# A change to a kernel

A Trainium2 kernel in raw Bass. Each change is traced through the code before it is run; then its result is given, and at the end why.

## The inputs

From the reference program:

~~~python
kernel_name = 'mk_decoder_preln_d2_seqx_r8_7fca3c'
~~~

The reference program's inputs, by name, type and shape:

~~~text
x: float32 [4, 256, 128]
ctx_1024: float32 [4, 256, 128]
mask_BxS2_ik0: int32 [4, 256]
L0_attn_wq: float32 [128, 128]
L0_attn_wk: float32 [128, 128]
L0_attn_wv: float32 [128, 128]
L0_xattn_Wq: float32 [128, 128]
L0_xattn_Wk: float32 [128, 128]
L0_xattn_Wv: float32 [128, 128]
L0_xattn_Wo: float32 [128, 128]
L0_xattn_W_bias: float32 [256, 256]
L0_ffn_w_gate: float32 [8, 128]
L0_ffn_w_in: float32 [8, 512, 128]
L0_ffn_w_out: float32 [8, 128, 512]
L1_attn_Wq: float32 [128, 128]
L1_attn_bq: float32 [128]
L1_attn_Wk: float32 [128, 128]
L1_attn_bk: float32 [128]
L1_attn_Wv: float32 [128, 128]
L1_attn_bv: float32 [128]
L1_attn_Wo: float32 [128, 128]
L1_attn_bo: float32 [128]
L1_xattn_WQ: float32 [128, 128]
L1_xattn_WK: float32 [128, 128]
L1_xattn_WV: float32 [128, 128]
L1_xattn_WO: float32 [128, 128]
L1_ffn_Wg: float32 [4, 128, 4]
L1_ffn_bg: float32 [4, 4]
L1_ffn_W1: float32 [4, 128, 512]
L1_ffn_b1: float32 [4, 512]
L1_ffn_W2: float32 [4, 512, 128]
L1_ffn_b2: float32 [4, 128]
~~~

## The kernel

This version passes the check below. Parts that the changes do not touch are left out, as marked.

~~~python
import concourse.bass as bass
from concourse import mybir
from contextlib import ExitStack
B, T, D = 4, 256, 128
H, DH = 16, 8
P = 128
NT = B * T // P
TPB = T // P
HALF = B * T // 2
HPG = 4
G = H // HPG
QUAD = P // HPG
MAXROW = 3 * DH
E0, F0 = 8, 512
E1, F1, R1 = 4, 512, 4
FC = F1 // P
FIRST_BANKS = (6, 7, 4, 5)
LATE_BANKS = (2, 3, 7, 2)
LN_EPS, Z_EPS = 1e-5, 1e-6
class OwnOrder:
    def __init__(self, engine, semaphore):
        self.engine, self.semaphore, self.base, self.n = engine, semaphore, 0, 0
    def mark(self, instruction):
        instruction.then_inc(self.semaphore, 1)
        self.n += 1
    def wait(self):
        self.engine.wait_ge(self.semaphore, self.base + self.n)
    def step(self, instruction):
        self.mark(instruction)
        self.wait()
    def loop(self, i, per):
        self.outer, self.per = self.base + self.n, per
# ... lines 33 to 36 left out
def decoder_kernel(nc, w, out):
    f32, f32r, bf16 = mybir.dt.float32, mybir.dt.float32r, mybir.dt.bfloat16
    ALU, ACT, AX = mybir.AluOpType, mybir.ActivationFunctionType, mybir.AxisListType
    ds = bass.ds
    ctx = ExitStack()
    with ctx:
        def sb(name, shape, dt=f32):
            return ctx.enter_context(nc.sbuf_tensor(name, shape, dt))
        def sem(name):
            return ctx.enter_context(nc.semaphore(name))
        x = sb("x", [P, NT, D])
        ident = sb("ident", [P, P])
        later = sb("later", [P, TPB, P])
        masked = sb("masked", [P, 2, TPB + 1, P])
        one_row = sb("one_row", [P, 1])
# ... lines 52 to 78 left out
        early = ExitStack()
        def sb_early(name, shape, dt=f32):
            return early.enter_context(nc.sbuf_tensor(name, shape, dt))
# ... lines 82 to 89 left out
        v_tok = sb_early("v_tok", [P, NT, D])
        ctx_max = sb_early("ctx_max", [P, TPB, D])
        early.close()
        w1hi = sb("w1hi", [P, E1, F1], f32r)
# ... lines 94 to 101 stand in the diff
        vare = sb("vare", [P, NT])
        xn = sb("xn", [P, NT, D])
# ... lines 104 to 106 left out
        ps = ctx.enter_context(nc.psum_tensor("ps", [P, 8, 512], f32))
# ... lines 108 to 116 left out
        qk = sb("qk", [P, G, 2, T], f32r)
        km = bigr[:, 4096:8192].rearrange("p (h t) -> p h t", h=H)
# ... lines 119 to 140 left out
        cwb = big[:, 2048:6144].rearrange("p (u n) -> p u n", u=8)
# ... lines 142 to 145 left out
        oN = sb("oN", [P, TPB, D])
        odif = sb("odif", [P, TPB, D])
        vmean = sb("vmean", [P, B, D])
        mxq = sb("mxq", [P, 2, 2 * TPB, 32])
        sumq = sb("sumq", [P, 2, 2 * TPB, 32])
        lg = sb("lg", [P, NT * E0])
        rank = sb("rank", [P, NT * E0])
        selh = sb("selh", [P, NT * E0])
        lsel = sb("lsel", [P, NT * E0])
# ... lines 155 to 165 stand in the diff
                S[name] = sem(name)
            return S[name]
        LAYERS = ("at0", "xa0", "ff0", "at1", "xa1", "ff1")
        def ln(L, each):
            return each * LAYERS.index(L)
        block = ctx.enter_context(nc.Block())
        def wait(engine, semaphore, value):
            if not isinstance(value, int) or value > 0:
                engine.wait_ge(semaphore, value)
        AFT_SLOT = 2
        QUERY_SLOTS = {10: (1, 0), 14: (1, 1), 2: (0, 2), 6: (0, 3)}
        QUERIES_OUT = {11: (1, 0), 15: (1, 1), 3: (0, 2), 7: (0, 3)}
        KEY_SLOTS = {7: (1, 0), 8: (1, 1), 15: (1, 2), 0: (0, 3)}
# ... lines 179 to 184 stand in the diff
                return b + ahead, g
            return None
        def pipelined(slot, beside={}, early={}):
# ... lines 188 to 199 left out
        def _(sp):
            def load(name, dst, src):
                sp.dma_start(dst, src).then_inc(s("ld_" + name), 16)
# ... lines 203 to 220 left out
            load("xa1", later[:, :, :], w["later"])
            load("xa1", mask_i[:, :], w["mask"])
            load("ff1", wg1[:, :, :], w["wg1"])
            load("ff1", bg1[:, :, :], w["bg1"].partition_broadcast(P))
# ... lines 225 to 231 stand in the diff
                load("ff0", dst[:, e, :, :], w[src][:, e, :, :])
# ... lines 233 to 240 stand in the diff
                    for j in range(HPG):
                        rows = slice(QUAD * j, QUAD * j + QUAD)
                        sp.dma_start(km[rows, HPG * g + j, :].bitcast(f32), qk[rows, g, 1, :].bitcast(f32)
                                     ).then_inc(s(L + "_km%d" % g), 16)
                    between(n)
            sp.wait_ge(s("const"), 6)
            padded_keys("at0", lambda n: expert_weights(n - G) if G <= n < G + E0 else None)
            sp.wait_ge(s("we_pe"), E0)
# ... lines 249 to 254 stand in the diff
                sp.wait_ge(s("final"), hf + 1)
                sp.dma_start(rows[:, n, :], x[:, n, :]).then_inc(s("stored"), 16)
            sp.wait_ge(s("stored"), 32)
        @block.gpsimd
        def _(pool):
            own = OwnOrder(pool, s("pool_own"))
            pool.sem_inc(s("ff1_pad"), 2)
# ... lines 262 to 265 left out
            pool.memset(km[:, :, :].bitcast(f32), 0.0).then_inc(s("const"), 1)
            pool.wait_ge(s("const"), 5)
            pool.memset(vaug[:, :, :, DH:DH + 1], 1.0).then_inc(s("const"), 1)
            pool.wait_ge(s("const"), 6)
            def rstds(L, hf):
                n = slice(4 * hf, 4 * hf + 4)
                pool.wait_ge(s("ln_mv"), ln(L, NT) + 4 * hf + 4)
                own.step(pool.tensor_scalar(vare[:, n], mv[:, n, 1], LN_EPS, None, ALU.add))
                pool.tensor_tensor(rstd[:, n], vare[:, n], halfs[:, n], ALU.pow).then_inc(s("ln_rstd"), 1)
            def head_values(L, vals, b, g):
                pool.wait_ge(s(L + "_pv"), G * b + g + 1)
                pool.tensor_copy(vaug[:, :, HPG * g:HPG * g + HPG, 0:DH],
                                 vals[:, ds(TPB * b, TPB), HPG * DH * g:HPG * DH * (g + 1)]
                                 .rearrange("p k (h d) -> p k h d", d=DH)).then_inc(s(L + "_vaug"), 1)
            for hf in range(2):
                rstds("at0", hf)
            pool.wait_ge(s("ld_sel"), 32)
            pool.tensor_copy(selr[:, :, :, :, :], sel).then_inc(s("sel_r"), 1)
            for n, a in enumerate((1, 0)):
# ... lines 285 to 290 stand in the diff
                                   ALU.subtract).then_inc(s("at0_lo1"), 1)
            pool.wait_ge(s("at0_vev"), 1)
            for g in range(G):
                head_values("at0", v_tok, 0, g)
            pool.wait_ge(s("ld_rope"), 16)
            for n, a in enumerate((1, 0)):
# ... lines 297 to 301 left out
                own.wait()
                pool.tensor_tensor(rot1[1][:, a, :], rot1[1][:, a, :], rot2[1][:, a, :], ALU.add).then_inc(s("at0_sum1"), 1)
            for n, a in enumerate((1, 0)):
                pool.wait_ge(s("at0_hi"), 4 + n + 1)
                pool.tensor_tensor(qlo[:, a, HALF:2 * HALF], rot1[1][:, a, :], qhi[:, a, HALF:2 * HALF].bitcast(f32),
                                   ALU.subtract).then_inc(s("at0_lo1"), 1)
            def context_differences(k):
                pool.wait_ge(s("ctx_mx"), 1)
                pool.tensor_tensor(ek[:, k, :, :], ek[:, k, :, :],
                                   ctx_max[:, k:k + 1, :].broadcast_to([P, B, D]), ALU.subtract).then_inc(s("ctx_kd"), 1)
            pool.wait_ge(s("at0_vev"), 2)
            for b in range(1, B):
                for g in range(G):
# ... lines 315 to 317 left out
                    if b == 2 and g == 0:
                        pool.wait_ge(s("ld_l0"), 64)
                        pool.tensor_tensor(expbT[:, :, :], wbiasT[:, :, :], wbiasT[:, :, :], ALU.subtract
# ... lines 321 to 330 stand in the diff
                pool.wait_ge(s("xa0_rec"), hf + 1)
                pool.wait_ge(s("xa0_dne"), 2 * hf + 2)
                pool.tensor_tensor(ratio[:, c], ratio[:, c], weights[:, c], ALU.mult).then_inc(s("xa0_rat"), 1)
# ... lines 334 to 358 left out
            pool.wait_ge(s("ln_xn"), ln("at1", NT) + NT)
            pool.tensor_tensor(x[:, :, :], x[:, :, :], bo1[:, :].unsqueeze(1).broadcast_to([P, NT, D]), ALU.add
# ... lines 361 to 366 stand in the diff
                pool.affine_select(blocks, blocks, [[0, TPB], [1, P]], ALU.is_ge, 0.0, base=0, channel_multiplier=-1
# ... lines 368 to 381 left out
            def round_(r):
                for u in range(2 * E1):
                    U, hf = 2 * E1 * r + u, u // E1
                    c = slice(hf * HALF, hf * HALF + HALF)
                    pool.wait_ge(s("ff1_cmb"), 2 + U + 1)
                    pool.wait_ge(s("ff1_pad"), 2 + U)
                    pool.tensor_tensor(cur[:, c], cur[:, c], yw[:, u % 2, :], ALU.add).then_inc(s("ff1_pad"), 1)
# ... lines 389 to 391 left out
        def _(act):
            for L in ("at0", "xa1"):
# ... lines 394 to 400 stand in the diff
            def evacuate_xnT(L, hf, bank=None):
                act.wait_ge(s("ln_xT"), ln(L, 2) + hf + 1)
                act.activation(xnT[:, hf * HALF:hf * HALF + HALF], ps[:, bank or 6 + hf, :], ACT.Copy
                               ).then_inc(s("ln_xnT"), 1)
            def context(n, bank):
# ... lines 406 to 408 left out
                act.activation(v1_tok[:, n, :], ps[:, bank, 2 * D:3 * D], ACT.Copy).then_inc(s("ctx_ev"), 1)
            def self_values(hf, bank):
                act.wait_ge(s("at0_v"), hf + 1)
                act.activation(v_tok[:, 4 * hf:4 * hf + 4, :], ps[:, bank, :].rearrange("p (n d) -> p n d", d=D),
                               ACT.Copy).then_inc(s("at0_vev"), 1)
            def raw_projection(n):
                k = (2, 3, 0, 1)[n]
                act.wait_ge(s("at0_qk"), 4 + n + 1)
                act.activation((rot1[1], rot2[1])[k % 2][:, k // 2, :], ps[:, LATE_BANKS[n], :], ACT.Copy
                               ).then_inc(s("at0_raw"), 1)
            def rotated(ready, a, cols, source):
# ... lines 420 to 426 stand in the diff
            def evacuate_queries(L, b, g):
                act.wait_ge(s(L + "_qst"), G * (b - 1) + g + 1)
                act.activation(qk[:, g, 0, :], ps[:, 6, 0:T], ACT.Identity, bias=one_row[:, :]
# ... lines 430 to 437 stand in the diff
            context(1, 5)
            evacuate_xnT("at0", 0)
# ... lines 440 to 451 left out
            def late_values():
# ... lines 453 to 466 left out
            def attention(L, causal, early={}):
                def slot(k, b):
                    if queries := stacked(QUERIES_OUT, k, b):
                        evacuate_queries(L, *queries)
                    if keys := stacked(KEYS_OUT, k, b):
                        evacuate_keys(L, *keys)
                    if b == B and not causal and k == AFT_SLOT + 1:
                        evacuate_aft_sums(0)
                    if not causal and b == 2 and k == 3:
                        context_keys()
                    if not causal and b == 2 and k == 14:
                        context_bias()
                    if head := lagging(k, b, 7):
                        bb, h = head
                        act.wait_ge(s(L + "_s"), H * bb + h + 1)
                        if h % HPG == 0:
                            act.wait_ge(s(L + "_pv"), G + G * bb + h // HPG - 1)
                        c = slice(P if causal else 0, TPB * T)
                        act.activation(prob[:, h % 8, c], ps[:, 2 + h % 2, c], ACT.Exp, scale=DH ** -0.5
                                       ).then_inc(s(L + "_exp"), 1)
                    if k in (1, 9) and b >= 1:
                        gg = k // 8
                        act.wait_ge(s(L + "_pv"), G + G * (b - 1) + 2 * gg + 2)
                        act.activation(oT[:, 2 * gg:2 * gg + 2, :], ps[:, 4, :].rearrange("p (g t) -> p g t", g=2),
                                       ACT.Copy).then_inc(s(L + "_oT"), 1)
                    if causal and k == 14 and b >= 1:
                        act.wait_ge(s(L + "_onT"), b)
                        act.activation(oNT[:, :, :], ps[:, 7, 0:TPB * P].rearrange("p (t n) -> p t n", t=TPB),
                                       ACT.Copy).then_inc(s(L + "_onTev"), 1)
                pipelined(slot, {9: lambda: evacuate_xnT("ff1", 0, 1)} if causal else {}, early)
            attention("at0", False, {0: lambda: raw_projection(0), 1: lambda: raw_projection(1),
                                     2: lambda: raw_projection(2), 4: lambda: raw_projection(3), 6: late_values,
                                     9: lambda: context(4, 7), 11: lambda: context(5, 7), 12: rotated_late,
                                     13: lambda: context(6, 7), 15: lambda: context(7, 7)})
            evacuate_aft_sums(1)
            for hf in range(2):
# ... lines 503 to 506 left out
            for k in range(2):
                act.wait_ge(s("we_pe"), 4 * (k + 1))
                act.activation(we0[:, 4 * k:4 * k + 4, :], ps[:, 4 + k, :].rearrange("p (e d) -> p e d", d=D),
                               ACT.Copy).then_inc(s("we_ev"), 1)
            for hf in range(2):
                evacuate_xnT("ff0", hf)
            for hf in range(2):
                act.wait_ge(s("ctx_k1"), hf + 1)
                act.activation(k1hi[:, hf * HALF:hf * HALF + HALF], ps[:, 6 + hf, :], ACT.Copy).then_inc(s("ctx_hi"), 1)
# ... lines 516 to 591 left out
            def rounded_queries(hf, bank):
                act.wait_ge(s("xa1_q"), hf + 1)
                act.activation(qhi[:, 0, hf * HALF:hf * HALF + HALF], ps[:, bank, :], ACT.Copy).then_inc(s("xa1_hi"), 1)
            evacuate_xnT("xa1", 0, 6)
# ... lines 596 to 604 stand in the diff
                    act.wait_ge(s("ff1_up"), n + 1)
                    if c == 0:
                        act.wait_ge(s("ff1_dn"), U + 1)
                    act.activation(ghi[:, u % 2, c, :], ps[:, c, :], ACT.Gelu_apprx_tanh, bias=b1[:, u % E1, c:c + 1])
                    act.activation(ps[:, c, :], ps[:, c, :], ACT.Gelu_apprx_tanh,
                                   bias=b1[:, u % E1, c:c + 1]).then_inc(s("ff1_gel"), 1)
            def gate_tanh(Hf):
                act.wait_ge(s("ff1_dif"), Hf + 1)
# ... lines 613 to 619 stand in the diff
                    if u == 3:
                        gate_rows(H0 + 1, 1)
# ... lines 622 to 628 stand in the diff
                    if u == 5 and not last:
# ... lines 630 to 639 stand in the diff
        @block.vector
        def _(dve):
            own = OwnOrder(dve, s("dve_own"))
            v = nc.vector
            for L in ("at0", "xa1"):
                dve.sem_inc(s(L + "_red"), 2)
                dve.sem_inc(s(L + "_mrg"), 1)
                dve.sem_inc(s(L + "_on"), 1)
                dve.sem_inc(s(L + "_res"), TPB)
            dve.sem_inc(s("ff1_glo"), 4)
            dve.sem_inc(s("ff1_cmb"), 2)
            def ln_stats(L, hf):
                tiles = range(4 * hf, 4 * hf + 4)
                own.wait()
# ... lines 654 to 683 left out
            def context_maxima():
                dve.wait_ge(s("ctx_ev"), NT)
# ... lines 686 to 695 left out
            def reciprocal_weights(hf):
# ... lines 697 to 702 stand in the diff
                    if b == B and k == AFT_SLOT:
# ... lines 704 to 711 left out
                    if b < B:
# ... lines 713 to 715 left out
                        if causal:
                            dve.wait_ge(s(L + "_red"), H * b + k + 1)
                            for t in range(TPB):
                                at, n = place(t) * T, (t + 1) * P
# ... lines 720 to 729 left out
                    if k % HPG == 1 and (group := lagging(k, b, 5)):
                        bb, g = group[0], group[1] // HPG
                        dve.wait_ge(s(L + "_t"), G * bb + g + 1)
                        v.tensor_tensor(qk[:, g, 0, :], qk[:, g, 0, :].bitcast(f32), ps[:, 5, 0:T],
                                        ALU.subtract if causal else ALU.add).then_inc(s(L + "_mrg"), 1)
# ... lines 735 to 737 left out
                    if causal and k == 15 and p >= 0:
                        dve.wait_ge(s(L + "_wo"), p + 1)
                        xb = x[:, ds(TPB * p, TPB), :]
                        v.tensor_tensor(xb, xb, ps[:, 7, 0:TPB * D].rearrange("p (t d) -> p t d", t=TPB), ALU.add
                                        ).then_inc(s(L + "_res"), TPB)
# ... lines 743 to 758 stand in the diff
                            on.then_inc(s(L + "_on"), 1)
# ... lines 760 to 768 stand in the diff
            ln_normalise("xa0", 1)
            for hf in range(2):
                c = slice(hf * HALF, hf * HALF + HALF)
# ... lines 772 to 904 left out
            def queries_rest(hf, bank):
                c = slice(hf * HALF, hf * HALF + HALF)
                dve.wait_ge(s("xa1_hi"), hf + 1)
# ... lines 908 to 916 stand in the diff
            ln_normalise("xa1", 0)
            queries_rest(0, 0)
            cur = xnT
            def split_cur(hf):
                c = slice(hf * HALF, hf * HALF + HALF)
                own.step(v.tensor_copy(xhi[:, c], cur[:, c]))
                v.tensor_tensor(xlo[:, c], cur[:, c], xhi[:, c].bitcast(f32), ALU.subtract).then_inc(s("ff1_xs"), 1)
            def gate_a(Hf, r, bank=7):
                dve.wait_ge(s("ff1_lg"), Hf + 1)
# ... lines 926 to 928 left out
            def first_gates():
                dve.wait_ge(s("ln_xnT"), ln("ff1", 2) + 1)
                split_cur(0)
                gate_a(0, 0, 6)
            attention("xa1", True, "ff1", {12: first_gates},
                      {1: lambda: ln_normalise("xa1", 1), 6: lambda: queries_rest(1, 7), 8: constants})
# ... lines 935 to 945 stand in the diff
                    dve.wait_ge(s("ff1_gel"), n + 1)
                    if c == 0:
# ... lines 948 to 956 stand in the diff
            def add_experts(hf):
                dve.wait_ge(s("fin_T"), hf + 1)
                xb = x[:, 4 * hf:4 * hf + 4, :]
                v.tensor_tensor(xb, xb, ps[:, hf, :].rearrange("p (n d) -> p n d", d=D), ALU.add).then_inc(s("final"), 1)
            def round_(r, last):
                U0, H0 = 2 * E1 * r, 2 * r
                for u in range(2 * E1):
                    if u == 1:
                        dve.wait_ge(s("ff1_pad"), U0 + 2)
                        split_cur(1)
                    if u == 5 and not last:
                        dve.wait_ge(s("ff1_pad"), U0 + 2 + E1)
# ... lines 969 to 973 left out
                    if u == 5 and not last:
# ... lines 975 to 981 stand in the diff
                        gate_a(H0 + 2, r + 1)
            ln_stats("ff1", 1)
            gate_b(0)
# ... lines 985 to 991 stand in the diff
                own.end(R1 - 1)
            round_(R1 - 1, True)
            add_experts(1)
        @block.tensor
        def _(pe):
            for L in ("at0", "xa1"):
                pe.sem_inc(s(L + "_pv"), G)
            pe.sem_inc(s("ff1_dn"), 2)
            def transpose_xn(L, hf, bank=None):
                for i in range(4):
                    n = 4 * hf + i
                    pe.wait_ge(s("ln_xn"), ln(L, NT) + n + 1)
# ... lines 1004 to 1025 left out
            pe.wait_ge(s("ln_xnT"), ln("at0", 2) + 1)
# ... lines 1027 to 1033 left out
            def attention(L, causal, k_hi, k_lo, batch_ready, before_first, aft_sums=None, beside={}, early={}):
                sides = ((qhi[:, 0, :], qlo[:, 0, :]), (k_hi, k_lo))
                def stack_side(b, g, side, bank, half, rows):
                    c, o = slice(b * T, b * T + T), ps[:, bank, half * T:half * T + T]
                    pe.matmul(o, selr[rows, side, g, 0, :], sides[side][0][rows, c], start=True, stop=False)
                    return pe.matmul(o, selr[rows, side, g, 1, :], sides[side][1][rows, c], start=False, stop=True)
                def first_stacks():
                    pe.wait_ge(*batch_ready[0])
                    for g in range(G):
                        rows = slice(QUAD * g, QUAD * g + QUAD)
                        stack_side(0, g, 0, FIRST_BANKS[g], 0, rows)
                        stack_side(0, g, 1, FIRST_BANKS[g], 1, rows).then_inc(s(L + "_stk"), 1)
                def stack_queries(b, g):
                    if g % 2 == 0:
                        pe.wait_ge(s(L + "_kev"), 2 * (b - 1) + g // 2 + 1)
                    else:
                        pe.wait_ge(s(L + "_qev"), G * (b - 1) + g)
                    stack_side(b, g, 0, 6, 0, slice(0, P)).then_inc(s(L + "_qst"), 1)
                def stack_keys(b, g):
                    if g == 0:
# ... lines 1054 to 1060 stand in the diff
                        pe.wait_ge(s(L + "_qev"), G * (b - 1) + 2)
                    last = stack_side(b, g, 1, 6, g % 2, slice(0, P))
# ... lines 1063 to 1088 stand in the diff
                        at, first = place(t) * T, P if causal and t else 0
                        last = pe.matmul(ps[:, 2 + h % 2, at + first:at + T], km[:, h, t * P:t * P + P],
                                         qk[:, h // HPG, 0, first:T], start=True, stop=True)
                    return last
                def scores(k, b):
                    head = lagging(k, b, 7)
                    if b < B:
                        max_scores(b, k).then_inc(s(L + "_mx"), 1)
                    if head:
# ... lines 1098 to 1104 stand in the diff
                        last = pe.transpose(ps[:, 5, t * P:t * P + P], nmax[:, place(t), g, :], ident[:, :])
                    last.then_inc(s(L + "_t"), 1)
                def values(b, g):
                    pe.wait_ge(s(L + "_vaug"), G * b + g + 1)
                    if g % 2 == 0:
                        pe.wait_ge(s(L + "_oT"), TPB * b + g // 2 + 1)
                    if causal:
                        pe.wait_ge(s("xa1_sel"), H * b + HPG * g + HPG)
                    else:
                        pe.wait_ge(s(L + "_exp"), 2 + H * b + HPG * g + HPG)
# ... lines 1115 to 1170 left out
                                             expbT[:, t, :], start=(t == 0), stop=(t == TPB - 1))
                    last.then_inc(s("xa0_dn"), 1)
            def late_projections(k):
                if k == 0:
# ... lines 1175 to 1181 stand in the diff
                    rotary_projection(1, 3, LATE_BANKS[3])
                elif k == 5:
                    pe.wait_ge(s("at0_raw"), 3)
                    self_values(1, 7)
                elif k == 6:
                    pe.wait_ge(s("at0_raw"), 4)
# ... lines 1188 to 1194 left out
            pe.wait_ge(s("ln_xnT"), ln("at0", 2) + 2)
            pe.wait_ge(s("at0_vev"), 1)
            pe.wait_ge(s("ctx_ev"), NT // 2)
            attention("at0", False, qhi[:, 1, :], qlo[:, 1, :],
                      {0: (s("at0_lo"), 2), 1: (s("at0_lo1"), 2), 2: (s("at0_lo1"), 4)},
                      lambda: pe.wait_ge(s("at0_rot"), 8), aft_sums,
                      early={0: lambda: late_projections(0), 1: lambda: late_projections(1),
                             3: lambda: late_projections(3), 5: lambda: late_projections(5),
                             6: lambda: late_projections(6), 8: lambda: late_context(4), 10: lambda: late_context(5),
                             12: lambda: late_context(6), 14: lambda: late_context(7)})
            aft_sums(1)
            pe.wait_ge(s("ld_l0"), 64)
            for hf in range(2):
                transpose_xn("xa0", hf)
                pe.wait_ge(s("ln_xnT"), ln("xa0", 2) + hf + 1)
# ... lines 1210 to 1218 left out
            pe.wait_ge(s("ld_ff0"), E0 * 16)
# ... lines 1220 to 1247 left out
                                     start=True, stop=True)
                last.then_inc(s("ff0_y"), 1)
# ... lines 1250 to 1256 stand in the diff
                    pe.wait_ge(s("ff0_pa"), NT)
                    pe.wait_ge(s("ff0_pd"), NT)
# ... lines 1259 to 1261 left out
                pe.wait_ge(s("ln_xnT"), ln("at1", 2) + TPB * b // 4 + 1)
# ... lines 1263 to 1277 left out
            def turned_queries(b, a):
# ... lines 1279 to 1282 left out
                rows = (qk1, qk1c)[a]
# ... lines 1284 to 1287 left out
            def keys_values(b, a):
                if b >= 1:
                    pe.wait_ge(s("at1_bd"), b)
                rows = (qk1, qk1c)[a]
# ... lines 1292 to 1347 left out
            def query_projection(hf, bank):
                pe.wait_ge(s("ln_xnT"), ln("xa1", 2) + hf + 1)
# ... lines 1350 to 1354 left out
            def logits(Hf, hf, r, bank=7):
                pe.wait_ge(s("ff1_ctev"), Hf + 1)
                for n in range(4):
                    tile = 4 * hf + n
                    last = pe.matmul(ps[:, bank, n * E1:n * E1 + E1], cur[:, tile * P:tile * P + P],
                                     wg1[:, ds(r, 1), :], start=True, stop=True)
                last.then_inc(s("ff1_lg"), 1)
# ... lines 1362 to 1375 stand in the diff
                      early={3: late_tokens, 5: lambda: query_projection(1, 7)})
            pe.wait_ge(s("w1_lo"), 2 * E1)
            def up(U, u):
# ... lines 1379 to 1381 left out
                for k in range(FC):
                    pe.wait_ge(s("ff1_glo"), FC * U + k + 1)
                    f = slice(k * P, k * P + P)
# ... lines 1385 to 1395 stand in the diff
                o = ps[:, 4 + u % 2, :]
                for k in range(FC):
                    pe.wait_ge(s("ff1_glo"), 4 + FC * U + k + 1)
# ... lines 1399 to 1402 left out
            def tokens_first(hf):
                pe.wait_ge(s("ff1_pad"), 2 + 2 * E1 * R1 - (1 - hf) * E1)
                pe.wait_ge(s("ff1_glo"), 4 + FC * 2 * E1 * R1)
# ... lines 1406 to 1409 left out
            def round_(r, last):
                U0, H0 = 2 * E1 * r, 2 * r
                for u in range(2 * E1):
                    if u == 3:
                        pe.wait_ge(s("ff1_ctev"), 1 + H0 + 2)
                        pe.wait_ge(s("ff1_xs"), H0 + 2)
                    if u == 7 and not last:
# ... lines 1417 to 1423 stand in the diff
                    if u == 6 and not last:
# ... lines 1425 to 1428 left out
                    if u == 0:
                        pe.wait_ge(s("ff1_pad"), U0 + 2)
                        logits(H0 + 1, 1, r)
                    if u == 4 and not last:
                        pe.wait_ge(s("ff1_pad"), U0 + 2 + E1)
                        logits(H0 + 2, 0, r + 1)
            pe.wait_ge(s("ff1_xs"), 1)
            up(0, 0)
# ... lines 1437 to 1443 stand in the diff
                round_(r, False)
            round_(R1 - 1, True)
            tokens_first(1)
def shape_constants():
# ... lines 1448 to 1469 left out
    c["turn"] = np.ascontiguousarray(np.eye(P, dtype=f)[:, None, None, :] * c["sincos"][:, :, :, None]).astype(f)
    head = np.arange(D) // DH
    c["diag"] = (head[:, None] == head[None, :]).astype(f)
# ... lines 1473 to 1480 stand in the diff
    T_ = lambda m: np.ascontiguousarray(np.asarray(m).T)
    swap = np.arange(D) ^ 1
# ... lines 1483 to 1520 left out
~~~

## The check

Each version is built for the chip and then run in the instruction-level simulator with its race detector on. The run must end, and the outputs must be finite and agree with the reference within bounds. A version can fail by a data race, a semaphore race, a deadlock, NaN or inf, wrong values, a read of memory that it has not written, or a refusal by the build. The simulator fills memory that was never written with NaN and refuses most reads of bytes that still belong to an earlier tile.

## Change 1, to the kernel above

~~~diff
--- before.py
+++ after.py
@@ -94,8 +94,7 @@
         w1lo = sb("w1lo", [P, E1, F1], f32r)
         w2hi = sb("w2hi", [P, E1, FC, D], f32r)
         w2lo = sb("w2lo", [P, E1, FC, D], f32r)
-        cwT = sb("cwT", [P, 2, HALF], f32r)
-        sel_er = sb("sel_er", [P, E1, P], f32r)
+        cwT = sb("cwT", [E1, 2, HALF])
         stats = sb("stats", [P, NT, 6])
         mv = sb("mv", [P, NT, 2])
         rstd = sb("rstd", [P, NT])
@@ -155,11 +154,9 @@
         half_sum = sb("half_sum", [P, NT])
         dif = sb("dif", [P, NT * E0])
         cw = sb("cw", [P, NT * E0])
-        cwr = sb("cwr", [P, NT * E0], f32r)
-        cwhl = sb("cwhl", [P, 4, 2 * E1])
-        sel_e = sb("sel_e", [2 * E1, E1, P])
         oNT = sb("oNT", [P, TPB, P])
         rs = sb("rs", [P, TPB, H])
+        gates = nc.dram_tensor("gates", (2, E1, HALF), f32, kind="Internal").ap()
         S = {}
         def s(name):
             if name not in S:
@@ -179,6 +176,10 @@
         KEYS_OUT = {9: (1, 0), 1: (0, 1)}
         def place(t):
             return TPB - 1 - t
+        def layer_of(L):
+            return 1 + ("at0", "xa1").index(L)
+        def copied(g, b):
+            return 16 * HPG * (b if g < 2 else b + 1)
         def stacked(table, k, b):
             ahead, g = table.get(k, (0, 0))
             if k in table and 1 <= b + ahead < B:
@@ -225,7 +226,6 @@
             load("ff1", b1[:, :, :], w["b1"])
             load("ff1", b2[:, :], w["b2"])
             load("ff1", tie1[:, :, :], w["tie1"].partition_broadcast(P))
-            load("ff1", sel_e[:, :, :], w["sel_e"])
             def expert_weights(part):
                 e = slice(2 * (part // 2), 2 * (part // 2) + 2)
                 dst, src = ((wi0, "wi0"), (wo0, "wo0"))[part % 2]
@@ -233,8 +233,10 @@
             def padded_keys(L, between=lambda n: None):
                 for n in range(B * G):
                     b, g = n // G, n % G
+                    if n < 2:
+                        continue
                     if b == 0:
-                        sp.wait_ge(s(L + "_stkev"), g + 1)
+                        sp.wait_ge(s(L + "_stkev"), g + 3)
                     else:
                         sp.wait_ge(s(L + "_kev"), 2 * (b - 1) + g // 2 + 1)
                         sp.wait_ge(s(L + "_s"), H * (b - 1) + HPG * g + HPG)
@@ -249,6 +251,13 @@
             load("w1", w1f, w["w1"])
             load("w1", w2f, w["w2"])
             padded_keys("xa1")
+            for Hf in range(2 * R1):
+                hf = Hf % 2
+                sp.wait_ge(s("ff1_ctev"), 1 + Hf + 1)
+                sp.dma_start(gates[hf], cwT[:, hf, :]).then_inc(s("ff1_gates"), 16)
+                sp.wait_ge(s("ff1_gates"), 16 * (Hf + 1))
+                sp.dma_start(cwb[:, E1 * hf:E1 * hf + E1, :], gates[hf].partition_broadcast(P)
+                             ).then_inc(s("ff1_cwb%d" % hf), 16)
             rows = out.rearrange("(n p) d -> p n d", p=P)
             for hf in range(2):
                 n = slice(4 * hf, 4 * hf + 4)
@@ -285,6 +294,12 @@
                 pool.wait_ge(s("at0_rot"), 4 + 2 * (n + 1))
                 pool.tensor_tensor(rot1[0][:, a, T:2 * T], rot1[0][:, a, T:2 * T], rot2[0][:, a, T:2 * T], ALU.add
                                    ).then_inc(s("at0_sum1"), 1)
+            def second_keys(L):
+                pool.wait_ge(s(L + "_stkev"), 4)
+                for j in range(HPG):
+                    rows = slice(QUAD * j, QUAD * j + QUAD)
+                    pool.tensor_copy(km[rows, HPG + j, :], qk[rows, 1, 1, :].bitcast(f32)).then_inc(s("keys1"), 1)
+            second_keys("at0")
             for n, a in enumerate((1, 0)):
                 pool.wait_ge(s("at0_hi"), 2 + n + 1)
                 pool.tensor_tensor(qlo[:, a, T:2 * T], rot1[0][:, a, T:2 * T], qhi[:, a, T:2 * T].bitcast(f32),
@@ -321,10 +336,8 @@
                                            ).then_inc(s("ctx_kd"), 1)
             pool.wait_ge(s("ctx_ek"), 1)
             pool.tensor_tensor(ekv, ek, ekv, ALU.mult).then_inc(s("ctx_ekv"), 1)
-            pool.memset(cwT[:, :, :].bitcast(f32), 0.0).then_inc(s("zeroed"), 1)
-            pool.memset(sel_er[:, :, :].bitcast(f32), 0.0).then_inc(s("zeroed"), 1)
             pool.memset(first_row[:, :], 0.0).then_inc(s("zeroed"), 1)
-            pool.wait_ge(s("zeroed"), 3)
+            pool.wait_ge(s("zeroed"), 1)
             pool.memset(first_row[0:1, :], 1.0).then_inc(s("zeroed"), 1)
             def ratios(hf):
                 c = slice(hf * HALF, hf * HALF + HALF)
@@ -361,6 +374,7 @@
                                ).then_inc(s("at1_bo"), 1)
             for hf in range(2):
                 rstds("xa1", hf)
+            second_keys("xa1")
             def masked_probabilities(b, h):
                 pool.wait_ge(s("xa1_exp"), 2 + H * b + h + 1)
                 blocks = prob[:, h % 8, P:P + TPB * P].rearrange("p (t q) -> p t q", t=TPB)
@@ -394,7 +408,6 @@
                 act.sem_inc(s(L + "_exp"), 2)
                 act.sem_inc(s(L + "_oT"), 1)
             act.sem_inc(s("ff1_ctev"), 1)
-            act.sem_inc(s("ff1_cwb"), 1)
             for name, dst, src in (("ident", ident[:, :], "ident"), ("ctx", ctxT[:, :], "ctxT"),
                                    ("ctx", wctx[:, :, :], "wctx")):
                 act.dma_start(dst, w[src]).then_inc(s("ld_" + name), 16)
@@ -420,7 +433,14 @@
                 act.wait_ge(*ready)
                 act.activation(qhi[:, a, cols], source, ACT.Copy).then_inc(s("at0_hi"), 1)
             def evacuate_first_stacks(L):
-                for g in range(G):
+                act.wait_ge(s(L + "_stk"), 1)
+                act.activation(qk[:, 0, 0, :], ps[:, FIRST_BANKS[0], 0:T], ACT.Identity, bias=one_row[:, :]
+                               ).then_inc(s(L + "_stkev"), 1)
+                for j in (1, 3):
+                    rows = slice(QUAD * j, QUAD * j + QUAD)
+                    act.activation(km[rows, j, :], ps[rows, FIRST_BANKS[0], T:2 * T], ACT.Identity,
+                                   bias=one_row[rows, :]).then_inc(s(L + "_stkev"), 1)
+                for g in range(1, G):
                     act.wait_ge(s(L + "_stk"), g + 1)
                     act.activation(qk[:, g, :, :], ps[:, FIRST_BANKS[g], :].rearrange("p (a t) -> p a t", a=2),
                                    ACT.Identity, bias=one_row[:, :]).then_inc(s(L + "_stkev"), 1)
@@ -430,8 +450,10 @@
                                ).then_inc(s(L + "_qev"), 1)
             def evacuate_keys(L, b, gg):
                 act.wait_ge(s(L + "_kst"), 2 * (b - 1) + gg + 1)
+                if b == 1 and gg == 0:
+                    act.wait_ge(s("keys1"), HPG * layer_of(L))
                 for g in (2 * gg, 2 * gg + 1):
-                    act.wait_ge(s(L + "_km%d" % g), 16 * HPG * b)
+                    wait(act, s(L + "_km%d" % g), copied(g, b - 1))
                 act.activation(qk[:, 2 * gg:2 * gg + 2, 1, :], ps[:, 6, :].rearrange("p (g t) -> p g t", g=2),
                                ACT.Identity, bias=one_row[:, :]).then_inc(s(L + "_kev"), 1)
             context(0, 4)
@@ -596,9 +618,6 @@
             rounded_queries(0, 0)
             evacuate_first_stacks("xa1")
             attention("xa1", True, {4: lambda: evacuate_xnT("xa1", 1, 7), 6: lambda: rounded_queries(1, 7)})
-            def spread_weights(U, u):
-                act.wait_ge(s("ff1_bcd"), U + 1)
-                act.activation(cwb[:, u % 8, :], ps[:, 6, :], ACT.Copy).then_inc(s("ff1_cwb"), 1)
             def gelus(U, u):
                 for c in range(FC):
                     n = FC * U + c
@@ -613,7 +632,7 @@
                 act.activation(dif[:, 0:4 * E1], dif[:, 0:4 * E1], ACT.Tanh).then_inc(s("ff1_th"), 1)
             def gate_rows(Hf, hf, bank=7):
                 act.wait_ge(s("ff1_ct"), Hf + 1)
-                act.activation(cwT[0:2 * E1, hf, :], ps[0:2 * E1, bank, :], ACT.Copy).then_inc(s("ff1_ctev"), 1)
+                act.activation(cwT[:, hf, :], ps[0:E1, bank, :], ACT.Copy).then_inc(s("ff1_ctev"), 1)
             def round_(r, last):
                 U0, H0 = 2 * E1 * r, 2 * r
                 for u in range(2 * E1):
@@ -622,7 +641,6 @@
                     if u == 7 and not last:
                         gate_rows(H0 + 2, 0)
                     if not (last and u == 7):
-                        spread_weights(U0 + u + 1, u + 1)
                         gelus(U0 + u + 1, u + 1)
                     if u == 1:
                         gate_tanh(H0 + 1)
@@ -630,10 +648,8 @@
                         gate_tanh(H0 + 2)
             gate_tanh(0)
             gelus(0, 0)
-            act.wait_ge(s("zeroed"), 2)
             gate_rows(0, 0, 6)
             evacuate_xnT("ff1", 1, 5)
-            spread_weights(0, 0)
             with act.Fori(0, R1 - 1) as r:
                 round_(r, False)
             round_(R1 - 1, True)
@@ -697,6 +713,12 @@
                 c = slice(hf * HALF, hf * HALF + HALF)
                 dve.wait_ge(s("xa0_dne"), 2 * hf + 1)
                 v.reciprocal(weights[:, c], weights[:, c]).then_inc(s("xa0_rec"), 1)
+            def first_keys(L):
+                dve.wait_ge(s(L + "_stk"), 1)
+                for j in (0, 2):
+                    rows = slice(QUAD * j, QUAD * j + QUAD)
+                    v.tensor_scalar(km[rows, j, :], ps[rows, FIRST_BANKS[0], T:2 * T], one_row[rows, :], None, ALU.add
+                                    ).then_inc(s("keys0"), 1)
             def attention(L, causal, next_layer, beside={}, early={}):
                 def slot(k, b):
                     p = b - 1
@@ -743,16 +765,13 @@
                 def outputs(b, t):
                         dve.wait_ge(s(L + "_o"), TPB * b + t + 1)
                         o = ps[:, 7, :].rearrange("p (h c) -> p h c", c=QUAD)
-                        v.reciprocal(rs[:, t, :].unsqueeze(2), o[:, :, DH:DH + 1]).then_inc(s(L + "_rs"), 1)
-                        dve.wait_ge(s(L + "_rs"), TPB * b + t + 1)
+                        own.step(v.reciprocal(rs[:, t, :].unsqueeze(2), o[:, :, DH:DH + 1]))
                         on = v.tensor_tensor(oN[:, t, :].rearrange("p (h d) -> p h d", d=DH), o[:, :, 0:DH],
                                              rs[:, t, :].unsqueeze(2).broadcast_to([P, H, DH]), ALU.mult)
                         if causal:
-                            on.then_inc(s(L + "_on1"), 1)
-                            dve.wait_ge(s(L + "_on1"), TPB * b + t + 1)
-                            v.tensor_tensor(odif[:, t:t + 1, :], vmean[:, ds(b, 1), :], oN[:, t:t + 1, :],
-                                            ALU.subtract).then_inc(s(L + "_odif"), 1)
-                            dve.wait_ge(s(L + "_odif"), TPB * b + t + 1)
+                            own.step(on)
+                            own.step(v.tensor_tensor(odif[:, t:t + 1, :], vmean[:, ds(b, 1), :], oN[:, t:t + 1, :],
+                                                     ALU.subtract))
                             v.scalar_tensor_tensor(oN[:, t, :], odif[:, t, :], maskf[:, ds(TPB * b + t, 1)],
                                                    oN[:, t, :], ALU.mult, ALU.add).then_inc(s(L + "_on"), 1)
                         else:
@@ -760,9 +779,11 @@
                             dve.wait_ge(s(L + "_on"), 1 + TPB * b + t + 1)
                             xb = x[:, ds(TPB * b + t, 1), :]
                             v.tensor_tensor(xb, xb, oN[:, t:t + 1, :], ALU.add).then_inc(s(L + "_res"), 1)
+                first_keys(L)
                 pipelined(slot, beside, early)
                 dve.wait_ge(s(L + "_res"), TPB * B + TPB)
             dve.wait_ge(s("const"), 6)
+            dve.wait_ge(s("ld_sel"), 32)
             attention("at0", False, "xa0")
             ln_stats("xa0", 1)
             reciprocal_weights(1)
@@ -908,9 +929,7 @@
                 v.tensor_tensor(qlo[:, 0, c], ps[:, bank, :], qhi[:, 0, c].bitcast(f32), ALU.subtract
                                 ).then_inc(s("xa1_lo"), 1)
             def constants():
-                dve.wait_ge(s("ld_ff1"), 6 * 16)
-                dve.wait_ge(s("zeroed"), 2)
-                own.mark(v.tensor_copy(sel_er[0:2 * E1, :, :], sel_e[:, :, :]))
+                dve.wait_ge(s("ld_ff1"), 5 * 16)
                 own.mark(v.tensor_scalar(maskf[:, :], mask_i[:, :], 0, None, ALU.not_equal))
                 own.wait()
             dve.wait_ge(s("ld_xa1"), 48)
@@ -935,11 +954,8 @@
             def gate_b(Hf):
                 m = 4 * E1
                 dve.wait_ge(s("ff1_th"), Hf + 1)
-                own.step(v.scalar_tensor_tensor(cw[:, 0:m], dif[:, 0:m], 1.0, selh[:, 0:m], ALU.add, ALU.mult))
-                own.step(v.tensor_copy(cwr[:, 0:m], cw[:, 0:m]))
-                c3, r3 = (a[:, 0:m].rearrange("p (n e) -> p n e", e=E1) for a in (cw, cwr))
-                own.mark(v.tensor_copy(cwhl[:, :, 0:E1], r3.bitcast(f32)))
-                v.tensor_tensor(cwhl[:, :, E1:2 * E1], c3, r3.bitcast(f32), ALU.subtract).then_inc(s("ff1_cwd"), 1)
+                v.scalar_tensor_tensor(cw[:, 0:m], dif[:, 0:m], 1.0, selh[:, 0:m], ALU.add, ALU.mult
+                                       ).then_inc(s("ff1_cwd"), 1)
             def split_gelus(U, u):
                 for c in range(FC):
                     n = FC * U + c
@@ -948,9 +964,10 @@
                         dve.wait_ge(s("ff1_dn"), U + 1)
                     v.tensor_tensor(glo[:, u % 2, c, :], ps[:, c, :], ghi[:, u % 2, c, :].bitcast(f32), ALU.subtract
                                     ).then_inc(s("ff1_glo"), 1)
-            def combine(U, u):
+            def combine(U, u, r):
                 dve.wait_ge(s("ff1_dn"), 2 + U + 1)
-                dve.wait_ge(s("ff1_cwb"), 1 + U + 1)
+                if u % E1 == 0:
+                    dve.wait_ge(s("ff1_cwb%d" % (u // E1)), 16 * (r + 1))
                 dve.wait_ge(s("ff1_pad"), U + 1)
                 v.scalar_tensor_tensor(yw[:, u % 2, :], ps[:, 4 + u % 2, :], b2[:, u % E1:u % E1 + 1], cwb[:, u, :],
                                        ALU.add, ALU.mult).then_inc(s("ff1_cmb"), 1)
@@ -975,7 +992,7 @@
                         gate_b(H0 + 2)
                     if last and u == 7:
                         add_experts(0)
-                    combine(U0 + u, u)
+                    combine(U0 + u, u, r)
                     if u == 0:
                         gate_a(H0 + 1, r)
                     if u == 4 and not last:
@@ -985,7 +1002,7 @@
             ln_normalise("ff1", 1)
             split_gelus(0, 0)
             dve.wait_ge(s("ln_xnT"), ln("ff1", 2) + 2)
-            per = 2 * 1 + 2 * (9 + 3)
+            per = 2 * 1 + 2 * 9
             with dve.Fori(0, R1 - 1) as r:
                 own.loop(r, per)
                 round_(r, False)
@@ -1054,7 +1071,7 @@
                         if b in batch_ready:
                             pe.wait_ge(*batch_ready[b])
                         if b == 1:
-                            pe.wait_ge(s(L + "_stkev"), G)
+                            pe.wait_ge(s(L + "_stkev"), G + 2)
                         else:
                             pe.wait_ge(s(L + "_qev"), G * (b - 1))
                     if g == 2:
@@ -1063,26 +1080,28 @@
                     if g % 2:
                         last.then_inc(s(L + "_kst"), 1)
                 def max_scores(b, h):
-                    g, rows, keys = h // HPG, slice(0, P), km[:, h, :]
-                    if b == 0:
-                        rows = slice(QUAD * (h % HPG), QUAD * (h % HPG) + QUAD)
-                        keys = qk[rows, g, 1, :]
-                        pe.wait_ge(s(L + "_stkev"), g + 1)
+                    g, j = h // HPG, h % HPG
+                    if b == 0 and g == 0:
+                        if j % 2 == 0:
+                            pe.wait_ge(s("keys0"), 2 * (layer_of(L) - 1) + j // 2 + 1)
+                        pe.wait_ge(s(L + "_stkev"), 1 + (j + 1) // 2)
+                    elif b == 0 and g == 1:
+                        if j == 0:
+                            pe.wait_ge(s(L + "_stkev"), 4)
+                        pe.wait_ge(s("keys1"), HPG * (layer_of(L) - 1) + j + 1)
                     elif h % HPG == 0:
-                        pe.wait_ge(s(L + "_km%d" % g), 16 * HPG * (b + 1))
+                        pe.wait_ge(s(L + "_km%d" % g), copied(g, b))
                         if b > 0:
                             pe.wait_ge(s(L + "_qev"), G * (b - 1) + g + 1)
                     pe.wait_ge(s(L + "_red"), H * b + h + 1)
                     for t in range(TPB):
                         at = place(t) * T
                         seen = (t + 1) * P if causal else T
-                        last = pe.matmul(ps[:, h % 2, at:at + seen], qk[rows, g, 0, t * P:t * P + P], keys[:, 0:seen],
+                        last = pe.matmul(ps[:, h % 2, at:at + seen], qk[:, g, 0, t * P:t * P + P], km[:, h, 0:seen],
                                          start=True, stop=True)
                     return last
                 def exp_scores(b, h):
                     if h % HPG == 0:
-                        if b == 0:
-                            pe.wait_ge(s(L + "_km%d" % (h // HPG)), 16 * HPG)
                         pe.wait_ge(s(L + "_mrg"), 1 + G * b + h // HPG + 1)
                     pe.wait_ge(s(L + "_exp"), H * b + h + 1)
                     for t in range(TPB):
@@ -1098,7 +1117,7 @@
                         exp_scores(*head).then_inc(s(L + "_s"), 1)
                 def transposed_maxima(b, g):
                     if b == 0 and g == 0:
-                        pe.wait_ge(s(L + "_stkev"), G)
+                        pe.wait_ge(s(L + "_stkev"), G + 2)
                     pe.wait_ge(s(L + "_red"), 2 + H * b + HPG * g + HPG)
                     pe.wait_ge(s(L + "_mrg"), G * b + g + 1)
                     for t in range(TPB):
@@ -1175,7 +1194,7 @@
                     rotary_projection(1, 0, LATE_BANKS[0])
                 elif k == 1:
                     rotary_projection(1, 1, LATE_BANKS[1])
-                    pe.wait_ge(s("at0_stkev"), 2)
+                    pe.wait_ge(s("at0_stkev"), 4)
                     rotary_projection(1, 2, LATE_BANKS[2])
                 elif k == 3:
                     pe.wait_ge(s("at0_raw"), 1)
@@ -1250,7 +1269,7 @@
             pe.wait_ge(s("ctx_vme"), 1)
             pe.wait_ge(s("ff0_dif"), 1)
             pe.wait_ge(s("ld_at1"), 8 * 16)
-            pe.wait_ge(s("zeroed"), 4)
+            pe.wait_ge(s("zeroed"), 2)
             transpose_xn("at1", 0, QT)
             def qkv_tiles(b):
                 if b == 0:
@@ -1362,14 +1381,14 @@
             def gate_rows(Hf, bank=7):
                 pe.wait_ge(s("ff1_cwd"), Hf + 1)
                 for n in range(4):
-                    last = pe.transpose(ps[0:2 * E1, bank, n * P:n * P + P], cwhl[:, n, :], ident[:, :])
+                    last = pe.transpose(ps[0:E1, bank, n * P:n * P + P], cw[:, n * E1:n * E1 + E1], ident[:, :])
                 last.then_inc(s("ff1_ct"), 1)
             def first_logits():
-                pe.wait_ge(s("ld_ff1"), 6 * 16)
+                pe.wait_ge(s("ld_ff1"), 5 * 16)
                 pe.wait_ge(s("ln_xnT"), ln("ff1", 2) + 1)
                 logits(0, 0, 0, 6)
             def late_tokens():
-                pe.wait_ge(s("xa1_stkev"), G)
+                pe.wait_ge(s("xa1_stkev"), G + 2)
                 transpose_xn("xa1", 1, 7)
             attention("xa1", True, k1hi[:, :], k1lo[:, :], {0: (s("xa1_lo"), 1), 2: (s("xa1_lo"), 2)}, lambda: None,
                       beside={8: lambda: transpose_xn("ff1", 0, 1), 11: first_logits},
@@ -1385,11 +1404,6 @@
                     pe.matmul(ps[:, k, :], w1hi[:, e, f], xhi[:, c], start=True, stop=False)
                     pe.matmul(ps[:, k, :], w1lo[:, e, f], xhi[:, c], start=False, stop=False)
                     pe.matmul(ps[:, k, :], w1hi[:, e, f], xlo[:, c], start=False, stop=True).then_inc(s("ff1_up"), 1)
-            def spread(U, u):
-                u = u % (2 * E1)
-                pe.wait_ge(s("ff1_cwb"), U + 1)
-                pe.matmul(ps[:, 6, :], sel_er[:, u % E1, :], cwT[:, u // E1, :], start=True, stop=True
-                          ).then_inc(s("ff1_bcd"), 1)
             def down(U, u):
                 e = u % E1
                 pe.wait_ge(s("ff1_cmb"), U + 1)
@@ -1417,7 +1431,6 @@
                         pe.wait_ge(s("ff1_ctev"), 1 + H0 + 3)
                         pe.wait_ge(s("ff1_xs"), H0 + 3)
                     if not (last and u == 7):
-                        spread(U0 + u + 1, u + 1)
                         up(U0 + u + 1, u + 1)
                     if u == 2:
                         gate_rows(H0 + 1)
@@ -1437,7 +1450,6 @@
             gate_rows(0, 6)
             transpose_xn("ff1", 1, 5)
             pe.wait_ge(s("ff1_ctev"), 2)
-            spread(0, 0)
             pe.wait_ge(s("xa1_res"), TPB + TPB * B)
             pe.wait_ge(s("ln_xnT"), ln("ff1", 2) + 2)
             with pe.Fori(0, R1 - 1) as r:
@@ -1473,8 +1485,6 @@
     c["diag_h"] = (head[:, None] == np.arange(H)[None, :]).astype(f)
     for n, E in (("tie0", E0), ("tie1", E1)):
         c[n] = (np.arange(E)[None, :] < np.arange(E)[:, None]).astype(f)
-    c["sel_e"] = np.ascontiguousarray(np.broadcast_to(
-        (np.arange(2 * E1)[:, None] % E1 == np.arange(E1)[None, :])[:, :, None], (2 * E1, E1, P))).astype(f)
     return c
 def laid_out(a):
     import numpy as np
~~~

### Trace

1. Hunks in order.
- 94: `cwT` becomes fp32 `[E1, 2, HALF]`; `sel_er` goes.
- 155: `cwr`, `cwhl`, `sel_e` go; DRAM `gates` (2, 4, 512) is added.
- 179: `layer_of`, `copied`.
- 225: five `ld_ff1` loads.
- 233: `padded_keys` skips n 0, 1; `_stkev` wait g+3.
- 249: SP copies `cwT` to `gates` to `cwb`; `ff1_gates`, `ff1_cwb0/1`.
- 285, 361: Pool `second_keys` writes `km` heads 4..7; `keys1`.
- 321: two memsets go; `zeroed` wait 1.
- 394: the `ff1_cwb` preset goes.
- 420: ACT writes `qk[:, 0, 0]` and `km` heads 1, 3 from bank 6.
- 430: `evacuate_keys` waits.
- 596 to 630: `spread_weights` goes; `gate_rows` copies 4 rows.
- 697, 760: DVE `first_keys` writes `km` heads 0, 2 from bank 6; `keys0`; wait on `ld_sel`.
- 743: `own.step` replaces three semaphores.
- 908 to 985: waits, `gate_b`, `combine`, `per`.
- 1054 to 1362: PE waits; `max_scores` reads `km` for b = 0; transposes read `cw`.
- 1385 to 1473: `spread` and `sel_e` go.

2. `_stkev` counts. ACT now gives 1 (queries of g 0), 2 (j=1), 3 (j=3), then 4, 5, 6 for g = 1, 2, 3. SP waits g+3: 5 for g=2, 6 for g=3. `G + 2` = 6 is the full count. The old value 2 meant g=1 evacuated, which is now 4, and `late_projections` and `second_keys` use 4. In `max_scores`, `1 + (j + 1) // 2` gives 1, 2, 2, 3 for j = 0..3, so head 1 waits 2 and head 3 waits 3. The counts agree.

3. `_km` counts. For g<2 the first DMA group is b=1, so after batch b the total is 64·b; for g≥2 it is 64·(b+1). That is `copied`. `evacuate_keys` with b=1, g=0 gives `copied(0, 0)` = 0, which `wait` skips; the read of `qk[rows, 1, 1, :]` by Pool is instead covered by `act.wait_ge(s("keys1"), HPG * layer_of(L))`, 4 for at0 and 8 for xa1. For b=3, g=2 the wait is 192, three groups. The removed `_km` wait in `exp_scores` is subsumed, since PE passed the same wait in `max_scores` seven slots earlier.

4. `keys0` and `keys1`. DVE adds 2 per layer; PE waits 1, 2 at j = 0, 2 in at0 and 3, 4 in xa1. Pool adds 4 per layer; PE waits 1..4, then 5..8. Each has one producing engine.

5. Do ACT and DVE collide in bank 6? Both are released by the same increment. ACT: `act.wait_ge(s(L + "_stk"), 1)` then `act.activation(qk[:, 0, 0, :], ps[:, FIRST_BANKS[0], 0:T], ...)`, which reads bank 6, columns 0..255, partitions 0..127. DVE: `dve.wait_ge(s(L + "_stk"), 1)` then `v.tensor_scalar(km[rows, j, :], ps[rows, FIRST_BANKS[0], T:2 * T], ...)` for j = 0, 2, which reads bank 6, columns 256..511, partitions 0..31 and 64..95. The split j (1, 3) on ACT against (0, 2) on DVE keeps the key copies in different quadrants, but ACT's query copy spans all four quadrants. `first_keys` has no wait on `_stkev`, and ACT has no wait on `keys0`. The Trainium skill, page "PSUM — Partial Sum Buffer", states that two engines on one bank and quadrant at once collide, a ScalarE read against a VectorE read included, and on disjoint columns too. Quadrants 0 and 2 of bank 6 are accessed by two engines with nothing between them, in at0 and again in xa1. This is a bank conflict.

6. Is DVE's read of bank 6 ordered before PE rewrites it? `stack_keys(1, 0)` runs at slot 7 of batch 0. PE has by then waited `keys0` ≥ 2 in `max_scores(0, 2)` at slot 2 and `_stkev` ≥ 6. That wait closes it.

7. Are engine writes to `km` ordered after the zeroing and after earlier readers? DVE has `dve.wait_ge(s("const"), 6)` and Pool has its own `const` wait. The new `ld_sel` wait guards `one_row`, whose load is left out. ACT's waits before `evacuate_first_stacks("at0")` are left out, as are the lines that would show whether anything overwrites the zero rows of `km` before xa1. No finding rests on those lines. The Pool copies start at partitions 0, 32, 64, 96 and touch SBUF only; the DVE scalar `one_row[rows, :]` starts with its input's partition.

8. Is `cwT[:, hf]` read by the DMA before ACT rewrites it? DMA Hf reads it and `ff1_cwb` Hf follows `ff1_gates` ≥ 16(Hf+1). DVE waits for `cwb%d` in `combine` at u=0 or 4 of round Hf//2. The rewrite is `gate_rows(Hf+2)`. For Hf=0: `gate_b(2)` at u==5 follows `combine(0)` on DVE, then `ff1_cwd`, `ff1_ct`, ACT. For Hf=1: `combine` at u=4 of round 0 precedes `gate_b(3)` in round 1. The chain orders it, and it also orders the rewrite of `gates[hf]`.

9. Is `cwb[:, 4hf:4hf+4]` rewritten while `combine` reads it? For Hf=2 the DMA follows ACT `gate_rows(2, 0)`, which follows `gate_b(2)` at u=5; `combine` u=0..3 were issued earlier, and `ff1_cwd` fires on completion of a later DVE instruction. For Hf=3, `gate_b(3)` in round 1 follows `combine` u=4..7 of round 0. Hf=7 is alike. Waits 16·(r+1) match one DMA per half per round, ending at 64. Whether the first write into `big[:, 2048:6144]` meets another alias cannot be read, as lines 119 to 145 are left out.

10. Is `cw` rewritten under PE's transposes? `gate_b(Hf+1)` follows `gate_a(Hf+1)`, which waits `ff1_lg`; `logits` waits `ff1_ctev` ≥ Hf+2, after the copy that follows the transposes. Ordered.

11. Remaining counts. `zeroed` ends at 2, matching PE. `ld_ff1` totals `wg1`, `bg1`, `b1`, `b2`, `tie1` = 80. `per` loses 2·3 marks with the three in `gate_b`, 26 to 20. The `own.step` calls in `outputs` sit in unrolled Python loops. SP's new loop waits on `ff1_ctev` 2..9; the preset 1 plus eight `gate_rows` reach 9, and none of them needs later SP work. SBUF use shrinks.

12. Weighing. The counts balance, so no deadlock is expected, and the gate path is ordered. The missing order of step 5 is present on every schedule and is met at the first stacks of at0, ahead of the unseen `km` alias questions of step 7, which could only give a race or bad values. The forecast is a PSUM bank conflict on bank 6 between ACT's query copy and DVE's `first_keys`.

Verdict before the run: it fails with a data race (chance of passing: 30 in 100).

### Result

The version failed with a data race.

~~~text
PsumBankConflict: PSUM bank conflict (core 0): Activation READ(ps) and the earlier DVE READ(ps) both use PSUM bank 6, partitions 0-31, and nothing orders them: the earlier instruction is DVE instruction #37 and engine Activation is only synchronized with DVE instructions through #34.
Prior Instruction I-1783 : DVE TensorScalarPtr wait:S[at0_stk]>=1 out=[dt.float32r@bigr_set+4096:[[8192, 32], [1, 256]]] in=[dt.float32@ps_set+3328:[[4096, 32], [1, 256]], dt.float32@one_row_set:[[1, 32], [1, 1]]] op0=AluOpType.add reverse0=False op1=AluOpType.bypass reverse1=False apply_transpose=False is_tensor_scalar_addr=False is_scalar_tensor_tensor=False is_tensor_tensor_scan=False negate_second_output=False  update:S[keys0]++1
Current Instruction I-726 : ACT Activation wait:S[at0_stk]>=1 out=[dt.float32r@qk_set:[[2048, 128], [1, 256]]] in=[dt.float32@ps_set+3072:[[4096, 128], [1, 256]], dt.float32@one_row_set:[[1, 128], [1, 1]], 1, 0] func=ActivationFunctionType.Identity  update:S[at0_stkev]++1
~~~

## Trying a fix

Step 5 found this fault. DVE #37 (I-1783) is `first_keys` reading columns 256..511 of bank 6; I-726 is ACT's query copy. Both wait only for `at0_stk` >= 1, and partitions 0-31 are shared. A repair can order the two; waiting for ACT's first `_stkev` keeps the split copies.

~~~diff
--- before.py
+++ after.py
@@ -715,5 +715,5 @@
                 v.reciprocal(weights[:, c], weights[:, c]).then_inc(s("xa0_rec"), 1)
             def first_keys(L):
-                dve.wait_ge(s(L + "_stk"), 1)
+                dve.wait_ge(s(L + "_stkev"), 1)
                 for j in (0, 2):
                     rows = slice(QUAD * j, QUAD * j + QUAD)
~~~

Count 1 of `_stkev` is the completed query copy, which itself followed `_stk` >= 1, so PE's stacks stay ordered too. ACT's next reads use quadrants 1 and 3, DVE's use 0 and 2. ACT needs nothing from `first_keys` before that count, and the line serves both layers, so a deadlock is unlikely. The remaining risk is a hidden fault: `km` aliases before xa1, or the gate DMAs. A pass is more likely than not. Chance of passing: 74 in 100.

The patched version failed with a data race.

~~~text
RaceCondition: Serialization hazard (Pool instruction with Q7 core 2 reading SBUF partitions 32-47 then Pool instruction with Q7 core 0 reading SBUF partitions 32-47): the earlier instruction is Pool instruction #18 and engine Pool is only synchronized with Pool instructions through #16 when the current instruction issues; two Q7 cores both reading, or both writing, the same 16 SBUF partitions at the same time can corrupt data and hang the Pool engine (seen on trn2 hardware). Make the Pool engine wait for the earlier instruction's completion before it issues the current one.
Earlier instruction:
I-314 :  PL TensorTensor wait:S[at0_rot]>=8 out=[dt.float32@big_set+256:[[8192, 128], [1, 256]]] in=[dt.float32@big_set+256:[[8192, 128], [1, 256]], dt.float32@big_set+1280:[[8192, 128], [1, 256]]] op=AluOpType.add  update:S[at0_sum1]++1
Current instruction:
[cut]
~~~

### A second try, on top of the first

The first fault is gone and another that it hid now shows. I-314, Pool #18, is the second full-width `at0_sum1` add; Pool is synchronized only through #16. The current instruction is cut, but it is a read at partitions 32-47 by core 0, likely the `second_keys` copy for j=1: its operand starts at partition 32, so core 0 serves what core 2 served in #18. `at0_stkev` >= 4 does not cover #18. In xa1 the last `rstds` likely stands in the same place. The slip recurs behind the copies, where a full-width Pool instruction follows. This repair waits for the preceding instruction's count, `at0_sum1` 2 and `ln_rstd` 10, and for all four `keys1` counts afterwards. The four copies touch disjoint partitions and need no waits between them.

~~~diff
--- before.py
+++ after.py
@@ -300,4 +300,6 @@
                     rows = slice(QUAD * j, QUAD * j + QUAD)
                     pool.tensor_copy(km[rows, HPG + j, :], qk[rows, 1, 1, :].bitcast(f32)).then_inc(s("keys1"), 1)
+                pool.wait_ge(s("keys1"), HPG * layer_of(L))
+            pool.wait_ge(s("at0_sum1"), 2)
             second_keys("at0")
             for n, a in enumerate((1, 0)):
@@ -375,4 +377,5 @@
             for hf in range(2):
                 rstds("xa1", hf)
+            pool.wait_ge(s("ln_rstd"), ln("xa1", 2) + 2)
             second_keys("xa1")
             def masked_probabilities(b, h):
~~~

The waits order full-width Pool work before and after the shifted copies in both layers. All counted increments come from Pool instructions issued earlier, so no cycle arises if the counts are right: two `at0_sum1` adds, and likely two `ln_rstd` per layer for five layers. A left-out increment could break these counts. Hidden faults in the xa1 `km` aliases or the gate DMAs remain possible, yet a pass is somewhat more likely. Chance of passing: 70 in 100.

The patched version passed the check.

The pass and the second message confirm that the `_stkev` wait removes the PSUM conflict and the Pool waits remove the core hazard; it was not run on a chip. The patch cures both. The two `rstds` calls before the copies in xa1 are printed, but the count `ln_rstd` 10 was a guess at left-out lines. No run tested the xa1 waits alone, nor the waits on `keys1` behind the copies; the second message shows only the missing order before the at0 copies. Given up is the overlap of ACT's query copy with DVE's key copies. ACT waiting on `keys0` before its query copy would also order them.

## Why change 1 failed

The deciding rule comes from the Trainium skill, page "PSUM — Partial Sum Buffer": two engines may not use one bank and quadrant at once, two readers on disjoint columns included. Different quadrants of one bank are allowed. Before the change ACT alone evacuated this bank, in one activation.

By that page a chip is harmed when the two reads overlap in time: it raises `PSUM_COLLISION` and the readers mostly get wrong data (not run on a chip).

The second fault has its own rule. A Pool compute instruction counts its Q7 cores from the start partition of the operand, so copies that start at 32, 64 or 96 give partitions to other cores than a full-width instruction does. The page "GPSIMD Engine Reference" states that consecutive Pool instructions are not a barrier between the cores. Before the change SP's DMAs made these key copies, and no Q7 compute instruction took part.

The trace in hindsight. Step 5 decided the first fault: it named bank 6, the shared `_stk` wait and the query copy spanning all four quadrants. The first message confirms quadrant 0 in at0; it does not speak of quadrant 2 or of xa1.

The trace missed the second fault. Step 7 listed the start partitions 0, 32, 64, 96 of the Pool copies, but stopped at "touch SBUF only" and did not ask which core serves them. The first fault hid it until the first try was run.

One reason does not match the code, though its conclusion stands: step 3 says that PE passed "the same wait" in `max_scores`, which holds only for g = 2, 3. For g = 0, 1 at b = 0 `max_scores` waits on `_stkev`, `keys0` and `keys1`, not on `_km`.

Step 3 ("seven slots earlier") rests on `lagging`, whose definition is not printed. Step 7 left the zero rows of `km` before xa1 open on unprinted lines. Steps 8 and 9 place `gate_b(3)` in round 1 from left-out lines, and step 10 likewise needs left-out lines to place `gate_b(H0 + 1)` after `gate_a(H0 + 1)`; the `ff1_lg` wait in `gate_a` is printed. The messages settle none of these; the patched version passed with those lines as they stand.

To carry over. When the evacuation of one PSUM bank is split between ScalarE and VectorE, list bank and 32-partition quadrant for every read on both engines, full-height copies included. Any shared bank and quadrant needs an order between the two accesses, direct or through a chain of semaphores, or a different bank, even on disjoint columns. When work moves to Pool at a start partition other than 0, check which core serves each 16 partitions. Where the core changes for partitions that both instructions read, or both write, see that a wait or an explicit drain, or a chain through other engines, orders the instructions before and after the change.
